# A change to a kernel

A Trainium2 kernel in raw Bass. Each change is traced through the code before it is run; then its result is given, and at the end why.

## The inputs

From the reference program:

~~~python
kernel_name = 'mk_xattn_ffn_d4_seqx_r4_1d71c7'
~~~

The reference program's inputs, by name, type and shape:

~~~text
x: float32 [8, 256, 256]
ctx_1024: float32 [8, 120, 256]
mask_BxS2x1_ff1: float32 [8, 120, 1]
mask_Bx1xSxS2_ik1: int32 [8, 1, 256, 120]
mask_BxS2_bk0: bool [8, 120]
mask_SxS2_bk1: bool [256, 120]
L0_xattn_Wk: float32 [256, 256]
L0_xattn_Wv: float32 [256, 256]
L0_xattn_Wq: float32 [256, 256]
L0_xattn_Wo: float32 [256, 256]
L0_ffn_W_in: float32 [2040, 256]
L0_ffn_b_in: float32 [2040]
L0_ffn_W_out: float32 [256, 2040]
L1_xattn_Wv: float32 [16, 16]
L1_xattn_Wk: float32 [16, 16]
L1_xattn_Wq: float32 [16, 16]
L1_ffn_w1: float32 [1024, 256]
L1_ffn_conv_w: float32 [1024, 1, 3]
L1_ffn_conv_b: float32 [1024]
L1_ffn_w2: float32 [256, 1024]
L2_xattn_wq: float32 [256, 256]
L2_xattn_bq: float32 [256]
L2_xattn_wk: float32 [256, 256]
L2_xattn_bk: float32 [256]
L2_xattn_wv: float32 [256, 256]
L2_xattn_bv: float32 [256]
L2_xattn_wo: float32 [256, 256]
L2_xattn_bo: float32 [256]
L2_ffn_w1_w: float32 [1024, 256]
L2_ffn_w1_s: float32 [1024]
L2_ffn_w2_w: float32 [1024, 256]
L2_ffn_w2_s: float32 [1024]
L2_ffn_h1_w: float32 [1024, 1024]
L2_ffn_h1_s: float32 [1024]
L2_ffn_h2_w: float32 [1024, 1024]
L2_ffn_h2_s: float32 [1024]
L2_ffn_w3_w: float32 [256, 1024]
L2_ffn_w3_s: float32 [256]
L3_xattn_Wqkv: float32 [256, 768]
L3_xattn_bqkv: float32 [768]
L3_xattn_Wo: float32 [256, 256]
L3_xattn_bo: float32 [256]
L3_ffn_Wg: float32 [256, 8]
L3_ffn_bg: float32 [8]
L3_ffn_W1: float32 [8, 256, 256]
L3_ffn_b1: float32 [8, 256]
L3_ffn_W2: float32 [8, 256, 256]
L3_ffn_b2: float32 [8, 256]
~~~

## The kernel

This version passes the check below. Parts that the changes do not touch are left out, as marked.

~~~python
from contextlib import ExitStack
import concourse.bass as bass
from concourse import mybir
F32 = mybir.dt.float32
BF16 = mybir.dt.bfloat16
F32R = mybir.dt.float32r
F16 = mybir.dt.float16
I32 = mybir.dt.int32
U8 = mybir.dt.uint8
ALU = mybir.AluOpType
ACT = mybir.ActivationFunctionType
AX = mybir.AxisListType
ds = bass.ds
B, S, D, SK = 8, 256, 256, 120
NT = B * S // 128
PAIRS = B // 2
TT = NT // PAIRS
TOK = TT * 128
K2 = D // 128
TREES, NODES = 8, 255
INNER, LEAVES = 127, 128
HID = 1024
HT = HID // 128
# ... lines 24 to 33 left out
SEEN = (2 * K2 + 2 * HT + 4) // PAIRS
# ... lines 35 to 48 left out
        self.first, self.last = (3, 10) if heads == 16 else (3, 25)
# ... lines 50 to 61 left out
L1X = Layer("l1x", 2, 1, 16, 1.0 / 16.0)
L2X = Layer("l2x", 4, 2, 16, 0.25)
L3X = Layer("l3x", 6, 3, 32, 8.0 ** -0.5).after(L2X)
LAYERS = (L1X, L2X, L3X)
class Signals:
    pass
def build(nc, a, out, phases=8):
# ... lines 69 to 77 left out
    def put(name, shape, dt, at=None):
        at = cursor if at is None else at
        t = nc.alloc_sbuf_tensor_at(name, shape, dt, offset=at[0])
        at[0] += size(shape, dt)
        assert at[0] <= limit, (name, at[0], limit)
        return t
# ... lines 84 to 87 left out
    m32 = put("m32", [128, TT, SK], I32)
    ident = put("ident", [128, 128], F32)
    identb = put("identb", [128, 128], BF16)
    ones = put("ones", [128, 128], F32)
# ... lines 92 to 98 left out
    veps = put("veps", [128, TT], F32)
    rstd = put("rstd", [128, TT], F32)
    nmean = put("nmean", [128, TT], F32)
    nmr = put("nmr", [128, TT], F32)
    mhalf = put("mhalf", [128, TT], F32)
    ceps = put("ceps", [128, TT], F32)
    tokm = put("tokm", [128, B], F32)
    negb = put("negb", [128, TREES], F32)
# ... lines 107 to 114 stand in the diff
    at = [r1]
    wkvo = put("wkvo", [128, K2, 512], F32, at)
    wqT0 = put("wqT0", [128, K2, D], F32, at)
    winT = put("winT", [128, K2, TREES * NODES], F32, at)
    woutT = put("woutT", [128, 2 * TREES, D], F32, at)
    end1 = at[0]
    at = [r1]
    wq3 = put("wq3", [128, K2, D], F32, at)
# ... lines 123 to 141 left out
    placei = put("placei", [128, NT], I32, at)
# ... lines 143 to 151 left out
    jtab = put("jtab", [1, 2, JOBS], I32, at)
# ... lines 153 to 183 left out
    yT = put("yT", [128, K2, TOK], F32, [at[0] - HT * TOK * 4])
# ... lines 185 to 200 left out
    seen = put("seen", [128, SEEN, HID], F32, at)
    seen_low = put("seen_low", [128, HID], I32, at)
# ... lines 203 to 284 left out
    jtok = put("jtok", [128, NO], I32, at)
    assert at[0] <= r5
    bank = [es.enter_context(nc.psum_tensor(f"bank{b}", [128, 512], F32)) for b in range(8)]
# ... lines 288 to 290 left out
    ld_x, ld_const, ld_l0, ld_in, ld_out_w, ld_l1, ld_l2, ld_h2, ld_l3 = (
        sem(n) for n in ("ld_x", "ld_const", "ld_l0", "ld_in", "ld_out_w", "ld_l1", "ld_l2", "ld_h2", "ld_l3"))
    ld_h1, w_copied = sem("ld_h1"), sem("w_copied")
    ld_x_rest, ld_l3x = sem("ld_x_rest"), sem("ld_l3x")
    ctx_ready, mask_ready = sem("ctx_ready"), sem("mask_ready")
    filled, wvo_ps, wvo_done, wsum, wsum_ps, wrcp, consts, bias_done = (
        sem(n) for n in ("filled", "wvo_ps", "wvo_done", "wsum", "wsum_ps", "wrcp", "consts", "bias_done"))
    ln_var, ln_rstd, xln_ready, xT_ps, xT_ready, res_done = (
        sem(n) for n in ("ln_var", "ln_rstd", "xln_ready", "xT_ps", "xT_ready", "res_done"))
# ... lines 300 to 302 left out
    Bf = Signals()
    Bf.logits, Bf.dec, Bf.act, Bf.cnt, Bf.msk, Bf.out = (
        sem("b_" + n) for n in ("logits", "dec", "act", "cnt", "msk", "out"))
    Ff = Signals()
    Ff.gate, Ff.silu, Ff.h0, Ff.p1, Ff.h1, Ff.p2, Ff.h2, Ff.out = (
        sem("f_" + n) for n in ("gate", "silu", "h0", "p1", "h1", "p2", "h2", "out"))
    Ff.xs, Ff.m0, Ff.g1, Ff.g2, Ff.down, Ff.yT, Ff.low, Ff.lowsum, Ff.long = (
        sem("f_" + n) for n in ("xs", "m0", "g1", "g2", "down", "yT", "low", "lowsum", "long"))
# ... lines 311 to 324 left out
    X = {}
    for L in (L1X, L2X):
# ... lines 327 to 332 left out
        if L is not L1X:
            s.oT, s.oTs, s.out, s.half, s.bo = (sem(L.name + "_" + n) for n in ("oT", "oTs", "out", "half", "bo"))
        X[L.name] = s
    X["l3x"] = X["l2x"]
# ... lines 337 to 344 left out
    LD_SEEN = 16 * SEEN
# ... lines 346 to 356 left out
    def _(sp):
# ... lines 358 to 360 left out
        sp.dma_start(ident[:], a["ident"]).then_inc(ld_const, 16)
# ... lines 362 to 384 left out
        for w, bd in (("bdq", bdq), ("bdk", bdk), ("bdv", bdv)):
            sp.dma_start(bd[:] if bd is not bdk else bd[:].rearrange("p h n -> p (h n)"), a[w]).then_inc(ld_l1, 16)
# ... lines 387 to 399 left out
        for i in range(PAIRS):
            if i >= 1:
                sp.wait_ge(Ff.low, i)
            for q in range(SEEN):
                sp.dma_start(seen[:, q, :], slices[SEEN * i + q]).then_inc(ld_h1, 16)
        for L in LAYERS:
            if phases <= L.phase:
                break
            s = X[L.name]
            if L is L3X:
# ... lines 410 to 414 left out
            sp.wait_ge(res_done, 4 * L.phase + 1)
            sp.wait_ge(wrcp, 1)
            if L is L3X:
                sp.dma_start(wg[:], kp(a["wg"])).then_inc(ld_l3, 16)
                sp.dma_start(bgB[:], a["bg"].partition_broadcast(128)).then_inc(ld_l3, 16)
            elif L is L1X:
# ... lines 421 to 426 left out
            with sp.Fori(0, PAIRS) as i:
                if L is not L3X:
# ... lines 429 to 434 left out
            if L is L2X and phases > 5:
                sp.wait_ge(mask_ready, 16 * 9)
                sp.wait_ge(res_done, 4 * 5 + 1)
                sp.dma_start(h2w[:], kp(w_in["h2T"])).then_inc(ld_h2, 16)
# ... lines 439 to 452 left out
        for j in range(NB):
            job_weights(j, sp.value_load(jtab[0:1, 1, j:j + 1], min_val=0, max_val=NE - 1))
        sp.wait_ge(Hf.sent, 16 * NT)
        for j in range(JOBS):
            if j >= NB:
                sp.wait_ge(Hf.out, j - NB + 1)
                job_weights(j, sp.value_load(jtab[0:1, 1, j:j + 1], min_val=0, max_val=NE - 1))
            job_rows(j, sp.value_load(jtab[0:1, 0, j:j + 1], min_val=0, max_val=NE * PLACES))
        for load, total in ((ld_x, 16), (ld_x_rest, 16), (ld_const, LD_CONST), (ld_l0, LD_L0), (ld_in, LD_IN), (ld_out_w, LD_OUT),
                            (ld_l1, LD_L1), (ld_l2, LD_L2), (mask_ready, (0, 16 * 5, 16 * 9)[sum(phases > q for q in (2, 4))]),
                            (w_copied, W_COPIED), (ld_h1, PAIRS * LD_SEEN + 64), (ld_h2, 16 if phases > 5 else 0),
# ... lines 464 to 473 left out
    def _(pool):
        pool.memset(mhalf[:], -0.5)
        pool.memset(ceps[:], LN_EPS)
        pool.memset(ones[:], 1.0)
        pool.memset(zeros[:], 0.0)
        pool.drain().then_inc(filled, 1)
        pool.sem_inc(res_done, 1)
        def rstd_of(n, shift=False, route=None):
            pool.wait_ge(ln_var, n)
            pool.tensor_tensor(veps[:], mv[:, :, 1], ceps[:], ALU.add)
            if route is not None:
# ... lines 485 to 489 left out
            if shift:
                pool.drain()
                if route is not None:
                    pool.tensor_copy(cells[:, TT * route:TT * route + TT, D + 3], rstd[:])
                last = pool.tensor_tensor(nmr[:], nmean[:], rstd[:], ALU.mult)
            last.then_inc(ln_rstd, 1)
        rstd_of(1)
        def add_bias(p, i):
            pool.wait_ge(xln_ready, 4 * p + i + 1)
# ... lines 499 to 505 stand in the diff
                    pool.tensor_tensor(rows(i), rows(i), boB[:, p // 2 - 2, :].unsqueeze(1).broadcast_to([128, TT, D]),
                                       ALU.add).then_inc(X["l2x"].bo, 1)
                if p == 2:
                    pool.wait_ge(xln_ready, 4 * p + i + 1)
                rstd_of(i + (4 * p + 2), p in (2, 4))
        pool.wait_ge(res_done, 4 * 6 + 1)
        pool.iota(acc[:, 0, :], pattern=[[PLACES // 128, NE]], base=0, channel_multiplier=0,
# ... lines 513 to 552 left out
    def _(dve):
# ... lines 554 to 572 left out
        def residual(i, half, ps):
            xs = x[:, ds(TT * i + 2 * half, 2), :].rearrange("p t d -> p (t d)")
            return dve.tensor_tensor(xs, xs, ps, ALU.add)
        def low_bits(i, q):
            dve.tensor_scalar(seen_low[:], seen[:, q, :].bitcast(I32), 0xFFF, None, ALU.bitwise_and)
            dve.drain()
            dve.tensor_reduce(lowmax[:, ds(i * SEEN + q, 1)], seen_low[:], AX.X, ALU.max)
        def split(hi, lo, v):
            dve.tensor_scalar(high[:].bitcast(I32), v.bitcast(I32), -4096, None, ALU.bitwise_and)
# ... lines 582 to 588 left out
        dve.tensor_copy(identb[:], ident[:])
        dve.tensor_copy(selm[:], ident[:, 0:SK])
# ... lines 591 to 595 left out
        def magnitudes(n, st):
            dve.wait_ge(ld_l1, LD_L1)
            dve.tensor_reduce(stage_sum[:, n:n + 1], st[:], AX.X, ALU.add, apply_absolute_value=True)
# ... lines 599 to 606 left out
            dve.drain()
        def ternary(n, st, q):
            dve.tensor_scalar(st[:], st[:], stage_ws[:, n:n + 1], MAGIC, ALU.mult, ALU.add)
            dve.drain()
            dve.tensor_scalar(st[:], st[:], MAGIC - 1, MAGIC + 1, ALU.max, ALU.min)
            dve.drain()
            dve.tensor_scalar(q[:].rearrange("p k n -> p (k n)"), st[:], MAGIC, None, ALU.subtract)
            if n == 1:
# ... lines 615 to 621 stand in the diff
                    dve.tensor_scalar(pvo[:, j, :], bank[j][0:SK, D:2 * D], tokm[0:SK, ds(i * 2 + j, 1)], None,
                                      ALU.mult).then_inc(A.pvo, 1)
                norm_rows(0, i)
                for j in range(2):
                    dve.wait_ge(A.g, i * 2 + (j + 1))
                    dve.tensor_copy(gS[:, j, :, :].rearrange("p k n -> p (k n)"), bank[j][:, :]).then_inc(A.gS, 1)
                for h in range(2):
                    dve.wait_ge(A.out, i * 2 + (h + 1))
                    residual(i, h, bank[4 + h][:, :])
                dve.drain().then_inc(res_done, 1)
        if phases > 1:
# ... lines 633 to 639 stand in the diff
                        dve.wait_ge(Bf.act, i * (2 * TREES) + (2 * p + c + 1))
# ... lines 641 to 647 stand in the diff
                    dve.tensor_scalar(dec0[0:INNER, p % 2, :], bank[2 + 2 * (p % 2)][0:INNER, :],
                                      negb[0:INNER, p:p + 1], None, ALU.is_gt).then_inc(Bf.dec, 1)
                    if p >= 1:
                        masked(p - 1)
                    if p == 2:
# ... lines 653 to 661 stand in the diff
                    for q in ((), (), (), (0, 1), (), (2, 3), (), (4, 5))[p]:
                        dve.drain()
                        if q == 0:
                            dve.wait_ge(ld_h1, i * LD_SEEN + LD_SEEN)
                        low_bits(i, q)
                dve.drain().then_inc(Ff.low, 1)
                masked(TREES - 1)
                dve.wait_ge(Bf.out, i + 1)
# ... lines 670 to 677 stand in the diff
            dve.drain()
            ln_stats(p, None)
        def logits_down(r):
            n, lg = ROUTES[r][1], (7, 2)[r]
            dve.wait_ge(Hf.lg, (PAIRS - 1, PAIRS)[r])
            dve.tensor_tensor(gl[:, 0:n, :], bank[lg][:, 0:n * NE].rearrange("p (t e) -> p t e", t=n),
                              bgB[:].unsqueeze(1).broadcast_to([128, n, NE]), ALU.add)
            dve.drain()
            dve.tensor_reduce(gmx[:, 0:n], gl[:, 0:n, :], AX.X, ALU.max)
# ... lines 687 to 689 left out
        def expert_choice(r):
# ... lines 691 to 694 left out
            dve.tensor_reduce(gmx[:, 0:n], gex[:, 0:n, :], AX.X, ALU.max)
            dve.tensor_reduce(gsum[:, 0:n], gex[:, 0:n, :], AX.X, ALU.add)
# ... lines 697 to 703 left out
            dve.tensor_reduce(gsum[:, 0:n], gv[:, 0:n, :], AX.X, ALU.max)
# ... lines 705 to 709 left out
            dve.tensor_reduce(ohsum[:], chosen.rearrange("p t e -> p e t"), AX.X, ALU.add)
            dve.drain()
            dve.tensor_tensor(acc[:, r + 1, :], acc[:, r, :], ohsum[:], ALU.add).then_inc(Hf.acc, 1)
        def places(r):
# ... lines 714 to 719 left out
            dve.tensor_reduce(placef[:, c], place[:, c, :], AX.X, ALU.add)
            dve.drain()
            dve.tensor_copy(placei[:, c], placef[:, c]).then_inc(Hf.place, 1)
        def attention(L):
            s, HG, dh, ph, n = X[L.name], L.hg, L.dh, L.phase, L.units
            K, Q = Kpad[L.name], Q2[L.name]
            rm = rm4 if HG == 4 else rm8
            w, hq = dh + 1, L.quarter
            first_mask = 16 * (5 if L is L2X else 1)
            dve.wait_ge(res_done, 4 * ph + 1)
# ... lines 730 to 736 stand in the diff
            for p in range(2):
                for b in range(2):
                    dve.memset(v2(L, b, p)[:, :, 0, dh:dh + 1], 1.0)
            def mask(k):
                dve.drain()
                if k >= 1:
                    dve.wait_ge(s.mt, TT * (L.c0 + k))
                if L is L3X:
# ... lines 745 to 750 left out
                else:
                    dve.wait_ge(mask_ready, first_mask + 16 * k)
                    for h in range(L.sets):
                        if L is L1X:
# ... lines 755 to 758 left out
            def value_rows(k):
                dve.wait_ge(s.vp, L.c0 + k + 1)
                ps = bank[7 if k else 4][0:SK, :].rearrange("p (b n) -> p b n", b=2)
                if L is L1X:
# ... lines 763 to 780 left out
            def low_queries(j, f):
                for g in (2 * f, 2 * f + 1):
# ... lines 783 to 785 left out
                    if L is L1X:
# ... lines 787 to 794 left out
            def maxima(j, m):
# ... lines 796 to 798 left out
                dve.tensor_reduce(MB[:, t, h0 // 8, SK + h0 % 8:SK + h0 % 8 + 4],
                                  b[:, 0:4 * SK].rearrange("p (h k) -> p h k", h=4), AX.X, ALU.max).then_inc(s.red, 1)
# ... lines 801 to 815 left out
            def consume(sg):
# ... lines 817 to 819 left out
                for t in range(2):
                    last = dve.tensor_reduce(pn[:, t, (sg % 2) * hq * w:(sg % 2 + 1) * hq * w]
                                             .rearrange("p (h d) -> p h d", h=hq), acc[:, t], AX.X, ALU.add)
                last.then_inc(s.pvc, 1)
            def normalise(sg):
# ... lines 825 to 828 left out
                if L is not L1X and i >= 1 and sg % 8 == 1:
# ... lines 830 to 835 left out
                if sg % 8 == 7:
                    if L is L1X:
                        dve.drain()
                        xs = x[:, TT * i:TT * i + TT, :]
                        dve.tensor_tensor(xs, xs, o[:], ALU.add).then_inc(res_done, 1)
# ... lines 841 to 848 left out
            def divide(sg):
                i, b, c0 = sg // 8, sg % 8 // 4, (sg % 4) * (D // 4)
                if L is not L1X and i >= 1 and sg % 8 == 0:
# ... lines 852 to 858 left out
                if sg % 8 == 7:
                    done = dve.drain()
                    if L is L1X:
                        xs = x[:, TT * i:TT * i + TT, :]
                        dve.tensor_tensor(xs, xs, o[:], ALU.add).then_inc(res_done, 1)
                    else:
                        done.then_inc(s.o, 1)
            def projected(i, h):
# ... lines 867 to 869 left out
                residual(i, h, bank[7][:, :]).then_inc(s.half if h == 0 else res_done, 1)
            mask(0)
            value_rows(0)
            for step in range(-n, PAIRS * n + L.projected[1] + 1):
                i, u = step // n, step % n
                ahead, after, before = 0 <= i + 1 < PAIRS, 0 <= i + 2 < PAIRS, 0 <= i - 1 < PAIRS
                if 0 <= step - 2 < PAIRS * n:
                    low_part(step - 2)
                sg, rest = (step - 3) // (n // 8) - 1, (step - 3) % (n // 8)
# ... lines 879 to 883 left out
                sl, rest = (step - 4) // (n // 8) - 1, (step - 4) % (n // 8)
# ... lines 885 to 900 left out
                if L is not L1X and before and u in L.projected:
                    projected(i - 1, L.projected.index(u))
                if 1 <= i + 2 <= PAIRS and u == L.stated:
                    dve.wait_ge(ln_rstd, 4 * ph + i + 2)
                    norm_stats(ph, i + 1)
                if L is L3X and i == PAIRS - 1:
# ... lines 907 to 920 left out
        if phases > 2:
            attention(L1X)
# ... lines 923 to 929 left out
        if phases > 3:
            dve.wait_ge(res_done, 4 * 3 + 1)
            dve.wait_ge(xln_ready, 4 * 3 + 1)
            def quantise_rows(i):
                dve.drain()
                dve.tensor_reduce(amax[:], xln[:], AX.X, ALU.max, apply_absolute_value=True)
# ... lines 936 to 944 left out
                for t in range(TT):
                    dve.tensor_scalar(dg[:, 0, t, :], ident[:], sdq[:, 0, t:t + 1], None, ALU.mult)
                dve.drain().then_inc(Df.xq, 1)
            def tap_weights(t):
                for j in range(3):
                    dve.tensor_scalar(taps[:, t, j, :], ident[:], cw[:, t, j:j + 1], None, ALU.mult)
# ... lines 951 to 966 left out
            def quantise_hidden(i):
                dve.wait_ge(Df.mt, i + 1)
                dve.tensor_reduce(amax[:], bank[7][:, :].rearrange("p (t n) -> p t n", t=TT), AX.X, ALU.max)
# ... lines 970 to 972 left out
                for t in range(TT):
                    dve.tensor_scalar(dg[:, 1, t, :], ident[:], qsc[:, 1, t:t + 1], None, ALU.mult)
# ... lines 975 to 982 left out
            def down_residual(i):
                dve.wait_ge(Df.out, i + 1)
                for t in range(TT):
                    xs = x[:, TT * i + t, :]
                    dve.scalar_tensor_tensor(out=xs, in0=bank[4 + t // 2][:, (t % 2) * D:(t % 2) * D + D],
                                             scalar=sdq[:, 1, t:t + 1], in1=xs, op0=ALU.mult, op1=ALU.add)
                dve.drain().then_inc(res_done, 1)
# ... lines 990 to 1010 left out
            for g in range(TILES3 + HT):
                i, t = g // HT, g % HT
                dve.drain()
                if g < TILES3:
                    if i == 0:
                        tap_weights(t)
                    dequantise(g)
                if 2 <= g < TILES3 + 2:
                    largest(g - 2)
                if t == 0 and i < PAIRS:
# ... lines 1021 to 1027 stand in the diff
                if t == 3 and i >= 1:
                    quantise_hidden(i - 1)
                if t >= 4 and i >= 1:
                    scaled_hidden(HT * (i - 1) + 2 * (t - 4))
                    scaled_hidden(HT * (i - 1) + 2 * (t - 4) + 1)
            down_residual(PAIRS - 1)
        if phases > 4:
            dve.wait_ge(ld_l2, LD_L2)
            dve.tensor_scalar(bias2[:, 2:6], bias2[:, 2:6], L2X.scale, None, ALU.mult)
            dve.tensor_scalar(bias2[:, 8:12], bias2[:, 8:12], L3X.scale, None, ALU.mult)
            dve.drain().then_inc(bias_done, 1)
            attention(L2X)
        if phases > 5:
            def split_inputs(n):
                dve.drain()
                dve.wait_ge(xT_ready, n)
                for k in range(K2):
# ... lines 1045 to 1052 stand in the diff
                                             scalar=s12[:, 1, t:t + 1], in1=raw[:, t % 2, :], op0=ALU.mult,
# ... lines 1054 to 1075 stand in the diff
            dve.wait_ge(Hf.cnt, 1)
            dve.tensor_tensor(counts[:], bank[0][0:1, 0:NE], starts[:], ALU.subtract)
            dve.drain()
            dve.tensor_scalar(counts[:], counts[:], 1.0 / 128, 63.5 / 128, ALU.mult, ALU.add)
            dve.drain()
            dve.tensor_scalar(counts[:], counts[:], MAGIC, None, ALU.add)
            dve.drain()
            dve.tensor_scalar(csum[:, 0, NE:], counts[:], MAGIC, None, ALU.subtract)
# ... lines 1084 to 1091 left out
            dve.tensor_reduce(jexp[:], past[:], AX.X, ALU.add)
            dve.drain()
            dve.tensor_reduce(jrowf[:, 0, :], pasts[:], AX.X, ALU.max)
# ... lines 1095 to 1135 left out
    @block.scalar
    def _(act):
        act.dma_start(anc_in[:], a["anc"].rearrange("p (c n) -> p c n", c=2)).then_inc(ld_const, 16)
        act.dma_start(sel_in[:], a["sel"].rearrange("p (h k) -> p h k", h=8)).then_inc(ld_const, 16)
        def evacuate_xT(n, first=6):
            act.wait_ge(xT_ps, n)
            act.activation(xT[:, 0, :], bank[first][:, :], ACT.Copy)
            act.activation(xT[:, 1, :], bank[first + 1][:, :], ACT.Copy)
# ... lines 1144 to 1150 stand in the diff
                                   scale=tokm[0:SK, ds(i * 2 + j, 1)]).then_inc(A.pk, 1)
                for j in range(2):
                    act.wait_ge(A.kvo, i * 2 + (j + 1))
                    act.activation(kvoS[:, j, :, :].rearrange("p k n -> p (k n)"), bank[2 + j][:, :],
                                   ACT.Copy).then_inc(A.kvoS, 1)
                evacuate_xT(i + 2)
# ... lines 1157 to 1163 stand in the diff
                        if c == 0:
                            act.wait_ge(Bf.dec, i * TREES + (p + 1))
                        if p >= 2:
# ... lines 1167 to 1173 stand in the diff
        def exponentials(r):
            n = ROUTES[r][1]
            act.wait_ge(Hf.gl, r + 1)
            act.activation(gex[:, 0:n, :], gl[:, 0:n, :], ACT.Exp).then_inc(Hf.gex, 1)
        def norm_rows(n):
            act.wait_ge(ln_rstd, n)
            act.wait_ge(xT_ps, n - 1)
            for t in range(TT):
# ... lines 1182 to 1184 left out
        def attention(L):
            s, ph, n = X[L.name], L.phase, L.units
            K, Q, M = Kpad[L.name], Q2[L.name], MBT[L.name]
            rm = rm4 if L.hg == 4 else rm8
            if L is not L1X:
                act.wait_ge(bias_done, 1)
            def keys(k):
# ... lines 1192 to 1194 left out
                for g in range(4):
                    ps = bank[(5 if k else 2) + g // 2][:, (g % 2) * 2 * SK:(g % 2) * 2 * SK + 2 * SK]
                    if L is L1X:
# ... lines 1198 to 1202 left out
            def high_queries(j, f):
                act.wait_ge(s.qp, 2 * (L.c0 + j) + f + 1)
                for g in (2 * f, 2 * f + 1):
                    src = slice(64 * (g % 2), 64 * (g % 2) + 64)
                    if L is L1X:
# ... lines 1208 to 1237 left out
            for step in range(-n, PAIRS * n + L.turned[1] + 1):
                i, u = step // n, step % n
                ahead, before = 0 <= i + 1 < PAIRS, 0 <= i - 1 < PAIRS
                if 0 <= step - 1 < PAIRS * n:
                    exponential(step - 1)
                if 0 <= step - 1 < PAIRS * n:
                    high_part(step - 1)
# ... lines 1245 to 1250 left out
                if L is not L1X and before and u in L.turned:
                    output_columns(i - 1, L.turned.index(u))
                if 1 <= i + 2 <= PAIRS and u == L.normed:
                    norm_rows(4 * ph + i + 3)
                if L is L3X and i == PAIRS - 1:
# ... lines 1256 to 1261 left out
                    if u in (15, 20):
                        evacuate_xT(4 * 7 + 2 + (15, 20).index(u), 5)
# ... lines 1264 to 1267 left out
                if 1 <= i + 2 <= PAIRS and u == L.columned:
                    evacuate_xT(4 * ph + i + 3, 5)
        if phases > 2:
            attention(L1X)
        if phases > 3:
# ... lines 1273 to 1306 left out
            for g in range(TILES3 + HT):
# ... lines 1308 to 1315 left out
                if t == 1 and i == PAIRS:
                    act.wait_ge(xT_ps, 4 * 3 + 5)
                    act.activation(xT[:, 0, :], bank[0][:, :], ACT.Copy)
                    act.activation(xT[:, 1, :], bank[1][:, :], ACT.Copy)
                    act.drain().then_inc(xT_ready, PAIRS)
                if t >= 4 and i >= 1:
                    rounded(HT * (i - 1) + 2 * (t - 4))
                    rounded(HT * (i - 1) + 2 * (t - 4) + 1)
# ... lines 1324 to 1330 stand in the diff
                        act.wait_ge(Ff.h0, i * HT + (t - 1))
                    act.activation(raw[:, t % 2, :], bank[2 * (t % 2)][:, :], ACT.Silu,
                                   scale=s12[:, 0, t:t + 1]).then_inc(Ff.silu, 1)
                for t in range(HT):
                    act.wait_ge(Ff.p1, i * HT + (t + 1))
                    if t < 2:
                        act.wait_ge(Ff.h0, i * HT + (HT - 1 + t))
                    else:
# ... lines 1339 to 1341 left out
                evacuate_xT(i + (4 * 5 + 2))
# ... lines 1343 to 1350 left out
                for c in range(K2):
                    act.wait_ge(Ff.down, i * K2 + (c + 1))
                    act.activation(yT[:, c, :], bank[4 + c][:, :], ACT.Copy, scale=s3c[:, c:c + 1]).then_inc(Ff.yT, 1)
# ... lines 1354 to 1369 left out
        if phases > 7:
            norm_rows(4 * 7 + 4)
            cell_rows(PAIRS - 1)
            evacuate_xT(4 * 7 + 4, 5)
# ... lines 1374 to 1380 left out
    def _(pe):
        def transpose_rows(n, first=6):
            pe.wait_ge(xln_ready, n)
            for k in range(K2):
                for t in range(TT):
                    last = pe.transpose(bank[first + k][:, t * 128:t * 128 + 128], xln[:, t, k * 128:k * 128 + 128],
                                        ident[:])
            last.then_inc(xT_ps, 1)
        def tok(t):
            return slice(t * 128, t * 128 + 128)
# ... lines 1391 to 1400 left out
        if phases > 0:
            for i in range(PAIRS):
                pe.wait_ge(res_done, i + 1)
# ... lines 1404 to 1422 left out
                pe.wait_ge(xT_ready, i + 1)
                for j in range(2):
                    pe.wait_ge(A.gS, i * 2 + (j + 1))
                    for q in range(2):
                        for k in range(K2):
                            last = pe.matmul(bank[4 + j][:, q * D:q * D + D], xT[:, k, tok(2 * j + q)],
                                             gS[:, j, k, :], start=(k == 0), stop=(k == K2 - 1))
                    last.then_inc(A.out, 1)
                transpose_rows(i + 2)
        if phases > 1:
# ... lines 1433 to 1442 stand in the diff
                    p = step
                    if p < TREES:
                        if p >= 2:
                            pe.wait_ge(Bf.act, i * (2 * TREES) + (2 * p - 2))
                        for c, n in ((0, INNER), (1, LEAVES)):
                            w0 = NODES * p + INNER * c
                            for k in range(K2):
                                last = pe.matmul(bank[2 + 2 * (p % 2) + c][0:n, :], winT[:, k, w0:w0 + n], xT[:, k, :],
                                                 start=(k == 0), stop=(k == K2 - 1))
                            last.then_inc(Bf.logits, 1)
                    p = step - 1
                    if 0 <= p < TREES:
                        pe.wait_ge(Bf.dec, i * TREES + (p + 1))
                        if p >= 1:
                            pe.wait_ge(Bf.msk, i * (2 * TREES) + 2 * p)
                        for c, n in ((0, INNER), (1, LEAVES)):
# ... lines 1459 to 1465 stand in the diff
                            for t in range(TT):
                                last = pe.matmul(bank[t // 2][:, (t % 2) * D:(t % 2) * D + D],
                                                 msk0[0:n, p % 2, c, tok(t)], woutT[0:n, 2 * p + c, :],
# ... lines 1469 to 1475 stand in the diff
                pe.wait_ge(ld_l3, LD_L3)
                pe.wait_ge(res_done, 4 * 6 + 1 + PAIRS - 1)
            b, c0 = (2, 0) if p == PAIRS - 1 else (7, TT * p)
            for t in range(TT):
                for k in range(K2):
                    last = pe.matmul(bank[b][:, (c0 + t) * NE:(c0 + t + 1) * NE], xT[:, k, tok(t)], wg[:, k, :],
                                     start=(k == 0), stop=(k == K2 - 1))
# ... lines 1483 to 1492 left out
        def attention(L):
            s, HG, dh, ph, w, n = X[L.name], L.hg, L.dh, L.phase, proj[L.name], L.units
            K, Q, M = Kpad[L.name], Q2[L.name], MBT[L.name]
            def keys(k):
                pe.wait_ge(ctx_ready, 16 * (4 * L.order - 3 + k))
                for g in range(4):
                    f = g // 2
                    for c in ((f,) if L is L1X else range(K2)):
                        lhs = bdk[:, g % 2, :] if L is L1X else w[1][:, c, g * 128:g * 128 + 128]
                        last = pe.matmul(bank[(5 if k else 2) + f][:, (g % 2) * 2 * SK:(g % 2) * 2 * SK + 2 * SK], lhs,
                                         ctxp[:, c, :], start=(L is L1X or c == 0), stop=(L is L1X or c == K2 - 1))
                last.then_inc(s.kp, 1)
            def values_in(k):
                if k >= 1:
                    pe.wait_ge(s.mbt, TT * (L.c0 + k))
                for b in range(2):
                    for f in range(K2):
                        ps = bank[7 if k else 4]
                        if L is L1X:
# ... lines 1512 to 1517 left out
            def queries(j, f):
                if f == 0:
                    pe.wait_ge(xT_ready, 4 * ph + j + 1)
                for k in ((f,) if L is L1X else range(K2)):
                    lhs = bdq[:] if L is L1X else w[0][:, k, f * 128:f * 128 + 128]
                    last = pe.matmul(bank[5 + f][:, :], lhs, xT[:, k, :], start=(L is L1X or k == 0),
                                     stop=(L is L1X or k == K2 - 1))
                last.then_inc(s.qp, 1)
            def approximate(j, m):
# ... lines 1527 to 1536 left out
                pe.matmul(ps, Q[j % 2][:, g, tok(t)], K[j % 2][:, 0, r0:r0 + 4, g, b * SK:b * SK + SK],
# ... lines 1538 to 1540 left out
            def transpose_maxima(j, t):
# ... lines 1542 to 1544 left out
                elif L is not L1X and j >= 2:
                    pe.wait_ge(res_done, 4 * ph + j)
# ... lines 1547 to 1594 left out
            def turn_output(i, k):
# ... lines 1596 to 1599 left out
                for t in range(TT):
                    last = pe.transpose(bank[7][:, tok(t)], o[:, t, k * 128:k * 128 + 128], ident[:])
                last.then_inc(s.oT, 1)
            def project(i, h):
                if h == 0:
                    pe.wait_ge(s.oTs, 2 * (L.c0 + i) + 2)
                else:
                    pe.wait_ge(s.half, L.c0 + i + 1)
                for t in range(2):
                    for k in range(K2):
                        last = pe.matmul(bank[7][:, t * D:t * D + D], oT[:, k, tok(2 * h + t)], w[3][:, k, :],
                                         start=(k == 0), stop=(k == K2 - 1))
                last.then_inc(s.out, 1)
# ... lines 1613 to 1619 stand in the diff
                i, u = step // n, step % n
                ahead, before = 0 <= i + 1 < PAIRS, 0 <= i - 1 < PAIRS
                if 0 <= step < PAIRS * n:
                    scores(step)
                if 0 <= step - 3 < PAIRS * n:
                    values(step - 3)
                if ahead and u in (0, 1):
                    queries(i + 1, u)
# ... lines 1628 to 1630 left out
                if L is not L1X and before and u in L.turned:
                    turn_output(i - 1, L.turned.index(u))
                if L is not L1X and before and u in L.projected:
# ... lines 1634 to 1636 left out
                if L is L3X and i == PAIRS - 1:
# ... lines 1638 to 1647 left out
                if 1 <= i + 2 <= PAIRS and u == L.columned:
                    if i + 2 < PAIRS:
                        pe.wait_ge(s.k32, L.c0 + i + 3)
                    transpose_rows(4 * ph + i + 3, 5)
        if phases > 2:
            attention(L1X)
        if phases > 3:
            def dequant_scales(i):
# ... lines 1656 to 1658 left out
                pe.matmul(bank[6][:, :], ones[:], dg[:, 0, :, :].rearrange("p t n -> p (t n)"), start=True,
# ... lines 1660 to 1668 left out
            def up(g):
# ... lines 1670 to 1674 left out
                for k in range(K2):
                    last = pe.matmul(bank[g % 2][:, :], w1q[:, k, tok(t)], xqT[:, i % 2, k, :], start=(k == 0),
# ... lines 1677 to 1687 left out
            def maxima(i):
# ... lines 1689 to 1691 left out
                for t in range(TT):
                    last = pe.transpose(bank[7][:, tok(t)], mrun[:, i % 2, tok(t)], ident[:])
                last.then_inc(Df.mt, 1)
            def hidden_scales(i):
                pe.wait_ge(Df.dgh, i + 1)
                pe.wait_ge(Df.sB, min(i + 3, PAIRS))
                pe.matmul(bank[6][:, :], ones[:], dg[:, 1, :, :].rearrange("p t n -> p (t n)"), start=True,
                          stop=True).then_inc(Df.qb, 1)
            def down(i):
                if i >= 1:
                    pe.wait_ge(res_done, 4 * 3 + 1 + i)
                for t in range(TT):
                    for k in range(HT):
                        if t == 0:
                            pe.wait_ge(Df.hq, i * HT + (k + 1))
                        last = pe.matmul(bank[4 + t // 2][:, (t % 2) * D:(t % 2) * D + D], hq[:, k, tok(t)],
                                         w2q[:, k, :], start=(k == 0), stop=(k == HT - 1))
                last.then_inc(Df.out, 1)
            pe.wait_ge(res_done, 4 * 3 + 1)
            pe.wait_ge(xT_ready, 4 * 3 + 1)
            dequant_scales(0)
            quantised_columns(0)
            for g in range(TILES3 + HT):
                i, t = g // HT, g % HT
                if g < TILES3:
# ... lines 1717 to 1723 stand in the diff
                    pe.wait_ge(Df.deq, TILES3)
                    for k in range(K2):
                        for q in range(TT):
                            last = pe.transpose(bank[k][:, tok(q)], xln[:, q, k * 128:k * 128 + 128], ident[:])
                    last.then_inc(xT_ps, PAIRS)
                if t == 3 and i >= 1:
                    maxima(i - 1)
                if t == 3 and i < PAIRS - 1:
# ... lines 1732 to 1740 left out
        def parts(ps, w, hi, lo, short, start, stop):
            if short:
                w, hi, lo = w.bitcast(F32R), hi.bitcast(F32R), lo.bitcast(F32R)
            pe.matmul(ps, w, hi, start=start, stop=False)
            return pe.matmul(ps, w, lo, start=False, stop=stop)
        def gates_and_first(i, short):
            for t in range(HT):
                if t >= 2:
                    pe.wait_ge(Ff.m0, i * HT + (t - 1))
                for n, wt in enumerate((f1, f2)):
                    for k in range(K2):
# ... lines 1752 to 1757 stand in the diff
                    pe.wait_ge(Ff.m0, i * HT + HT)
                if t >= 4:
                    pe.wait_ge(Ff.g1, i * HT + (t - 3))
                for k in range(HT):
                    if t == 0:
                        pe.wait_ge(Ff.h0, i * HT + (k + 1))
                    last = parts(bank[[4, 5, 0, 1][t % 4]][:, :], h1w[:, k, tok(t)], hah[:, k, :], hal[k][:],
                                 short, k == 0, k == HT - 1)
                last.then_inc(Ff.p1, 1)
        def second(i, short):
            for t in range(HT):
                if t >= 4:
                    pe.wait_ge(Ff.g2, i * HT + (t - 3))
                if t == 2:
                    pe.wait_ge(Ff.g1, i * HT + HT)
                for k in range(HT):
                    if t == 0:
                        pe.wait_ge(Ff.h1, i * HT + (k + 1))
                    last = parts(bank[[2, 3, 0, 1][t % 4]][:, :], h2w[:, k, tok(t)], hb[:, k, :], hbl[:, k, :],
                                 short, k == 0, k == HT - 1)
                last.then_inc(Ff.p2, 1)
            for k in range(HT):
                for c in range(K2):
                    if c == 0:
                        pe.wait_ge(Ff.h2, i * HT + (k + 1))
                    last = parts(bank[4 + c][:, :], f3[:, k, c * 128:c * 128 + 128], hah[:, k, :], hal[k][:],
                                 short, k == 0, k == HT - 1)
                    if k == HT - 1:
                        last.then_inc(Ff.down, 1)
# ... lines 1787 to 1816 stand in the diff
        def job_transposes(j):
            pe.wait_ge(Hf.norm, j + 1)
            if j >= 2:
                pe.wait_ge(Hf.xT, j - 1)
            for k in range(K2):
                last = pe.transpose(bank[4 + j % 2][:, tok(k)], jxln[:, j % NB, k * 128:k * 128 + 128], ident[:])
            last.then_inc(Hf.xt, 1)
        def job_up(j):
# ... lines 1825 to 1827 left out
            for f in range(K2):
                for k in range(K2):
                    last = pe.matmul(bank[j % 2][:, tok(f)], jw[:, j % NB, W1 + k * D + f * 128:W1 + k * D + f * 128 + 128], jxT[:, j % 3, k, :],
# ... lines 1831 to 1855 left out
def constants():
# ... lines 1857 to 1876 left out
    return {"ident": np.eye(128, dtype=np.float32), "anc": anc.reshape(128, -1), "sel": sel.reshape(128, -1),
            "tgt": tgt, "rm4": rm4, "rm8": rm8,
            "rev": np.broadcast_to(np.arange(NE, 0, -1, dtype=np.float32), (128, NE)).copy()}
def layout(v):
# ... lines 1881 to 1893 left out
    b_in = f["L0_ffn_b_in"].reshape(TREES, NODES)
    bin2 = np.zeros((128, TREES, 2), b_in.dtype)
# ... lines 1896 to 1937 left out
~~~

## The check

Each version is built for the chip and then run in the instruction-level simulator with its race detector on. The run must end, and the outputs must be finite and agree with the reference within bounds. A version can fail by a data race, a semaphore race, a deadlock, NaN or inf, wrong values, a read of memory that it has not written, or a refusal by the build. The simulator fills memory that was never written with NaN and refuses most reads of bytes that still belong to an earlier tile. The race detector takes semaphore waits and drains, with what follows from them, as order. Queue order serves between TensorE's matmuls and transposes, except in the row-tile case below; on another engine it does not order a compute instruction's write after an earlier compute instruction's read, whatever the distance. It also counts as data races, when nothing orders them, two engines on one PSUM bank and 32-partition quadrant, reads included; two matmuls from different row tiles of one tiling mode into one bank and quadrant; and two Pool instructions in which different Q7 cores both read or both write the same 16 partitions, the cores being counted from each operand's start partition. A wait on an engine's compute instruction covers its earlier compute instructions. Most reads of SBUF or PSUM bytes last written under another tensor's name are refused, padding included.

## Change 1, to the kernel above

~~~diff
--- before.py
+++ after.py
@@ -107,8 +107,8 @@
     bin2 = put("bin2", [128, TREES, 2], F32)
     tgt = put("tgt", [128, 2], F32)
     lowmax = put("lowmax", [128, SEEN * PAIRS], F32)
-    lowall = put("lowall", [128, 2], F32)
-    longw = put("longw", [128, 2], I32)
+    lowall = put("lowall", [128, 1], F32)
+    longw = put("longw", [128, 1], I32)
     anc = put("anc", [128, 2, 128], BF16)
     zeros = put("zeros", [128, CELL], F32)
     r1 = cursor[0]
@@ -499,7 +499,7 @@
             pool.tensor_tensor(rows(i), rows(i), boB[:, p // 2 - 2, :].unsqueeze(1).broadcast_to([128, TT, D]),
                                ALU.add).then_inc(X["l2x"].bo, 1)
         for p in range(6):
-            with pool.Fori(0, PAIRS) as i:
+            for i in range(PAIRS):
                 if p == 4:
                     pool.wait_ge(ld_l2, LD_L2)
                     pool.wait_ge(xln_ready, 4 * p + i + 1)
@@ -615,7 +615,7 @@
                 dve.drain().then_inc(wrcp, 1)
         if phases > 0:
             dve.wait_ge(ld_x_rest, 16)
-            with dve.Fori(0, PAIRS) as i:
+            for i in range(PAIRS):
                 norm_stats(0, i)
                 for j in range(2):
                     dve.wait_ge(A.pk, i * 2 + (j + 1))
@@ -633,7 +633,7 @@
             dve.wait_ge(ld_in, LD_IN)
             dve.tensor_scalar(negb[0:INNER, :], bin2[0:INNER, :, 0], -1.0, None, ALU.mult)
             dve.drain()
-            with dve.Fori(0, PAIRS) as i:
+            for i in range(PAIRS):
                 def masked(p):
                     dve.wait_ge(Bf.cnt, i * TREES + (p + 1))
                     for c, n in ((0, INNER), (1, LEAVES)):
@@ -641,7 +641,7 @@
                         dve.scalar_tensor_tensor(out=msk0[0:n, p % 2, c, :], in0=bank[6 + c][0:n, :],
                                                  scalar=tgt[0:n, c:c + 1], in1=act0[0:n, p % 2, c, :],
                                                  op0=ALU.is_equal, op1=ALU.mult).then_inc(Bf.msk, 1)
-                with dve.If(i == 2):
+                if i == 2:
                     weight_scales()
                 for p in range(TREES):
                     dve.wait_ge(Bf.logits, i * (2 * TREES) + (2 * p + 1))
@@ -653,9 +653,9 @@
                         norm_stats(1, i)
                     if p in (4, 6):
                         n, st, q = ((0, stage_w1, w1q), (1, stage_w2, w2q))[p // 2 - 2]
-                        with dve.If(i == 1):
+                        if i == 1:
                             magnitudes(n, st)
-                        with dve.If(i == 2 + n):
+                        if i == 2 + n:
                             ternary(n, st, q)
                     if p == 3:
                         norm_rows(1, i)
@@ -670,8 +670,7 @@
                 for h in range(2):
                     residual(i, h, bank[h][:, :])
                 dve.drain().then_inc(res_done, 1)
-            dve.tensor_reduce(lowall[:, 0:1], lowmax[:, 0:2 * K2 + HT], AX.X, ALU.max)
-            dve.tensor_reduce(lowall[:, 1:2], lowmax[:, 2 * K2 + HT:SEEN * PAIRS], AX.X, ALU.max)
+            dve.tensor_reduce(lowall[:], lowmax[:], AX.X, ALU.max)
             dve.drain().then_inc(Ff.low, 1)
         def route_stats(p):
             dve.wait_ge(ln_rstd, 4 * 7 + p)
@@ -730,7 +729,7 @@
             if L is L2X:
                 dve.wait_ge(ld_l2, LD_L2)
                 dve.wait_ge(Ff.lowsum, 1)
-                dve.tensor_copy(longw[:], bank[7][:, 0:2]).then_inc(Ff.long, 1)
+                dve.tensor_copy(longw[:], bank[7][:, 0:1]).then_inc(Ff.long, 1)
             for p in range(2):
                 dve.memset(V2[p][:], 0.0)
             dve.drain()
@@ -1021,7 +1020,7 @@
                     next_stats(i)
                 if t == 1 and i < PAIRS:
                     next_rows(i)
-                if t == 1 and i >= 2:
+                if t == 2 and i >= 2:
                     down_residual(i - 2)
                 if t == 2 and i < PAIRS - 1:
                     quantise_rows(i + 1)
@@ -1045,8 +1044,13 @@
                     if k:
                         dve.drain()
                     split(xhi[:, k, :], xlo[:, k, :], xT[:, k, :]).then_inc(Ff.xs, 1)
+            def down_residual(i):
+                for h in range(2):
+                    dve.wait_ge(Ff.out, i * 2 + (h + 1))
+                    residual(i, h, bank[6 + h][:, :])
+                dve.drain().then_inc(res_done, 1)
             split_inputs(4 * 5 + 1)
-            with dve.Fori(0, PAIRS) as i:
+            for i in range(PAIRS):
                 for t in range(HT):
                     dve.wait_ge(Ff.silu, i * HT + (t + 1))
                     dve.scalar_tensor_tensor(out=raw[:, t % 2, :], in0=bank[2 * (t % 2) + 1][:, :],
@@ -1054,22 +1058,21 @@
                                              op1=ALU.mult).then_inc(Ff.m0, 1)
                     dve.drain()
                     split(hah[:, t, :], hal[t][:], raw[:, t % 2, :]).then_inc(Ff.h0, 1)
+                    if t == 2 and i >= 1:
+                        down_residual(i - 1)
                 norm_stats(5, i)
                 norm_rows(5, i)
                 for t in range(HT):
                     dve.drain()
                     dve.wait_ge(Ff.g1, i * HT + (t + 1))
                     split(hb[:, t, :], hbl[:, t, :], raw[:, t % 2, :]).then_inc(Ff.h1, 1)
-                with dve.If(i < PAIRS - 1):
+                if i < PAIRS - 1:
                     split_inputs(i + (4 * 5 + 2))
                 for t in range(HT):
                     dve.drain()
                     dve.wait_ge(Ff.g2, i * HT + (t + 1))
                     split(hah[:, t, :], hal[t][:], raw[:, t % 2, :]).then_inc(Ff.h2, 1)
-                for h in range(2):
-                    dve.wait_ge(Ff.out, i * 2 + (h + 1))
-                    residual(i, h, bank[6 + h][:, :])
-                dve.drain().then_inc(res_done, 1)
+            down_residual(PAIRS - 1)
         if phases > 6:
             attention(L3X)
         def job_table():
@@ -1144,7 +1147,7 @@
             act.drain().then_inc(xT_ready, 1)
         evacuate_xT(1)
         if phases > 0:
-            with act.Fori(0, PAIRS) as i:
+            for i in range(PAIRS):
                 for j in range(2):
                     act.wait_ge(A.kv, i * 2 + (j + 1))
                     act.activation(pk[:, j, :], bank[j][0:SK, 0:D], ACT.Silu,
@@ -1157,7 +1160,7 @@
         for w, copy in w_in.items():
             act.dma_start(copy, a[w]).then_inc(w_copied, 16)
         if phases > 1:
-            with act.Fori(0, PAIRS) as i:
+            for i in range(PAIRS):
                 for p in range(TREES):
                     for c, n in ((0, INNER), (1, LEAVES)):
                         act.wait_ge(Bf.logits, i * (2 * TREES) + (2 * p + c + 1))
@@ -1167,7 +1170,7 @@
                             act.wait_ge(Bf.msk, i * (2 * TREES) + (2 * p - 2))
                         act.activation(act0[0:n, p % 2, c, :], bank[2 + 2 * (p % 2) + c][0:n, :], ACT.Silu,
                                        bias=bin2[0:n, p, c:c + 1]).then_inc(Bf.act, 1)
-                evacuate_xT(i + (4 * 1 + 2))
+                evacuate_xT(i + (4 * 1 + 2), 2)
         def cell_rows(i):
             act.wait_ge(res_done, 4 * 6 + 1 + i + 1)
             act.activation(cells[:, TT * i:TT * i + TT, 0:D], x[:, TT * i:TT * i + TT, :], ACT.Copy).then_inc(Hf.cells, 1)
@@ -1324,7 +1327,7 @@
         if phases > 4:
             attention(L2X)
         if phases > 5:
-            with act.Fori(0, PAIRS) as i:
+            for i in range(PAIRS):
                 for t in range(HT):
                     act.wait_ge(Ff.gate, i * HT + (t + 1))
                     if t >= 2:
@@ -1433,10 +1436,11 @@
             pe.wait_ge(consts, 1)
             pe.wait_ge(ld_in, LD_IN)
             pe.wait_ge(ld_out_w, LD_OUT)
-            with pe.Fori(0, PAIRS) as i:
-                pe.wait_ge(res_done, i + (4 + 1))
+            for i in range(PAIRS):
+                if i == 0:
+                    pe.wait_ge(res_done, 4 + 1)
                 pe.wait_ge(xT_ready, i + (4 + 1))
-                with pe.If(i == 2):
+                if i == 2:
                     pe.wait_ge(wsum, 1)
                     pe.matmul(bank[6][:, 0:2], ones[:], stage_sum[:], start=True, stop=True).then_inc(wsum_ps, 1)
                 for step in range(TREES + 2):
@@ -1459,7 +1463,12 @@
                             last = pe.matmul(bank[6 + c][0:n, :], anc[0:INNER, c, 0:n], dec0[0:INNER, p % 2, :],
                                              start=True, stop=True)
                         last.then_inc(Bf.cnt, 1)
+                    if step == TREES:
+                        pe.wait_ge(Bf.act, i * (2 * TREES) + (2 * TREES - 2))
+                        transpose_rows(i + (4 + 2), 2)
                     p = step - 2
+                    if p == 0 and i >= 1:
+                        pe.wait_ge(res_done, i + (4 + 1))
                     if 0 <= p < TREES:
                         for c, n in ((0, INNER), (1, LEAVES)):
                             pe.wait_ge(Bf.msk, i * (2 * TREES) + (2 * p + c + 1))
@@ -1469,7 +1478,6 @@
                                                  start=(p == 0 and c == 0 and t % 2 == 0),
                                                  stop=(p == TREES - 1 and c == 1), skip_group_check=True)
                 last.then_inc(Bf.out, 1)
-                transpose_rows(i + (4 + 2))
         def gate_logits(p):
             pe.wait_ge(xT_ready, 4 * 7 + p + 1)
             if p == 0:
@@ -1613,7 +1621,7 @@
             pe.wait_ge(res_done, 4 * ph + 1)
             if L is L2X:
                 pe.wait_ge(Ff.low, PAIRS + 1)
-                pe.matmul(bank[7][:, 0:2], ones[:], lowall[:], start=True, stop=True).then_inc(Ff.lowsum, 1)
+                pe.matmul(bank[7][:, 0:1], ones[:], lowall[:], start=True, stop=True).then_inc(Ff.lowsum, 1)
             keys(0)
             values_in(0)
             for step in range(-n, PAIRS * n + L.projected[1] + 1):
@@ -1717,7 +1725,7 @@
                     up(g)
                 if 1 <= g <= TILES3:
                     conv(g - 1)
-                if t == 0 and i >= 2:
+                if t == 1 and i >= 2:
                     down(i - 2)
                 if g == TILES3:
                     pe.wait_ge(xln_ready, 4 * 3 + 5)
@@ -1752,6 +1760,8 @@
                         last = parts(bank[2 * (t % 2) + n][:, :], wt[:, k, tok(t)], xhi[:, k, :], xlo[:, k, :],
                                      short, k == 0, k == K2 - 1)
                 last.then_inc(Ff.gate, 1)
+                if t == 1 and i >= 1:
+                    turn_down(i - 1)
             pe.wait_ge(res_done, i + (4 * 5 + 1))
             for t in range(HT):
                 if t == 2:
@@ -1787,30 +1797,28 @@
         if phases > 5:
             pe.wait_ge(ld_h1, PAIRS * LD_SEEN + 64)
             pe.wait_ge(Ff.long, 1)
-            long12 = pe.value_load(longw[0:1, 0:1])
-            long2 = pe.value_load(longw[0:1, 1:2])
-            with pe.Fori(0, PAIRS) as i:
-                pe.wait_ge(Ff.xs, i * K2 + K2)
-                with pe.If(long12 == 0):
-                    gates_and_first(i, True)
-                with pe.If(long12 != 0):
-                    gates_and_first(i, False)
-                transpose_rows(i + (4 * 5 + 2))
-                pe.wait_ge(ld_h2, 16)
-                with pe.If(long2 == 0):
-                    second(i, True)
-                with pe.If(long2 != 0):
-                    second(i, False)
-                pe.wait_ge(xT_ready, i + (4 * 5 + 2))
-                pe.wait_ge(Ff.yT, i * K2 + 1)
-                for c in range(K2):
-                    if c == 1:
-                        pe.wait_ge(Ff.yT, i * K2 + 2)
-                    for t in range(TT):
-                        last = pe.transpose(bank[6 + t // 2][:, (t % 2) * D + c * 128:(t % 2) * D + c * 128 + 128],
-                                            yT[:, c, tok(t)], ident[:])
-                        if c == 1 and t % 2:
-                            last.then_inc(Ff.out, 1)
+            long = pe.value_load(longw[0:1, 0:1])
+            def turn_down(i):
+                pe.wait_ge(xT_ready, 4 * 5 + 2 + i)
+                pe.wait_ge(Ff.yT, (i + 1) * K2)
+                for h in range(2):
+                    for t in (2 * h, 2 * h + 1):
+                        for c in range(K2):
+                            last = pe.transpose(bank[6 + h][:, (t % 2) * D + c * 128:(t % 2) * D + c * 128 + 128],
+                                                yT[:, c, tok(t)], ident[:])
+                    last.then_inc(Ff.out, 1)
+            def all_pairs(short):
+                for i in range(PAIRS):
+                    pe.wait_ge(Ff.xs, i * K2 + K2)
+                    gates_and_first(i, short)
+                    transpose_rows(i + (4 * 5 + 2))
+                    pe.wait_ge(ld_h2, 16)
+                    second(i, short)
+                turn_down(PAIRS - 1)
+            with pe.If(long != 0):
+                all_pairs(False)
+            with pe.If(long == 0):
+                all_pairs(True)
         if phases > 6:
             pe.wait_ge(ld_l3x, LD_L3X)
             attention(L3X)
~~~

### Trace

1. Hunks in order.
 - `lowall`, `longw` shrink from `[128, 2]` to `[128, 1]`.
 - Pool `Fori` over pairs becomes a Python loop.
 - DVE phases 0 and 1: unrolled, `dve.If` becomes `if`.
 - One `tensor_reduce` of all of `lowmax`.
 - `longw` copied from one column of bank 7.
 - Phase 3: `down_residual(i - 2)` goes from t = 1 to t = 2 on DVE.
 - Phase 5 DVE: `down_residual(i - 1)` after t = 2 of the next pair, banks 6 and 7, `Ff.out`, `res_done`.
 - Act: three loops unrolled, and `evacuate_xT(i + 6, 2)` in phase 1 reads banks 2 and 3.
 - PE phase 1: `res_done` wait moved to step 2 for i >= 1, `transpose_rows(i + 6, 2)` at step 8, behind `Bf.act`.
 - PE L2X: one-column matmul into bank 7.
 - PE phase 3: `down(i - 2)` at t = 1.
 - PE phase 5: `turn_down`, one `long`, `all_pairs` in two `If` blocks.

2. Low-bit words. SEEN = (4 + 16 + 4) // 4 = 6, so `lowmax` has 24 columns. `low_bits` covers columns 6i + q, q 0 to 5, i 0 to 3: all 24 written. `lowall[:]` is [128, 1], the matmul writes bank 7 column 0 under `Ff.lowsum`, the copy writes `longw[:]`, and `value_load(longw[0:1, 0:1])` follows `Ff.long`. All bytes read are written. One flag for both weight groups only picks the long path more often. Closed.

3. Unrolling. Counts such as `i * TREES + (p + 1)` keep their values with integer i. Magnitudes run at i = 1, `weight_scales` at i = 2, ternary at i = 2 and 3, as before. The second `down_residual` on DVE is defined after the phase 3 calls, so it rebinds nothing too soon. Closed.

4. Phase 3. At i = 2, t = 1, PE issues `down(0)`; its `hq` comes from t = 4..7 of i = 1. DVE reads the result at t = 2 through `Df.out`. Is `hq` overwritten early? Its next writes are at t >= 4, after DVE's `Df.out` wait. `down(1)` at i = 3 waits `res_done` 14, given by `down_residual(0)` at i = 2. No cycle appears.

5. Phase 5, pair 1. PE runs gates t = 0 (banks 0, 1) and t = 1 (banks 2, 3), then `turn_down(0)`: `xT_ready` >= 22 and `Ff.yT` >= 2, both from pair 0. It writes banks 6, 7. DVE after t = 2 waits `Ff.out` 1, 2 and raises `res_done` to 22. PE then meets `wait_ge(res_done, i + 21)` = 22. No deadlock. `transpose_rows(23)` rewrites banks 6, 7 only after `xln_ready` 23, which DVE raises in `norm_rows` after the residual. Banks 4, 5 are rewritten after the `yT` wait. Pair 3 ends in `turn_down(3)` (`xT_ready` 25, `Ff.yT` 8) and `down_residual(3)`: `res_done` 25.

6. Could `hah` be overwritten while `down` of the previous pair reads it, now that DVE no longer waits for `Ff.out` there? DVE's first write in pair 1 follows `Ff.silu`, which follows `Ff.gate`, a PE increment after those matmuls. Covered. `yT` lies over an 8 x 512 x 4 = 16384-byte range whose owner is left out; if `hb` or `hbl` owns it, the next write follows `Ff.g1`, hence `turn_down`. The owner cannot be settled, and the verdict does not use it.

7. Phase 1 inside a pair, i = 0. At step 8 PE has waited `Bf.dec` 8 and `Bf.act` 14. The 14th is p = 6, c = 1, so Act has finished bank 3; DVE's bank 2 read for p = 6 is covered by `Bf.dec`. Tree 7 uses banks 4, 5. `xln_ready` 6 comes from `norm_rows(1, 0)` at p = 3. So the transposes into banks 2, 3 are safe on entry. `xT` is last read at step 7 and Act overwrites it after `xT_ps`. Closed.

8. Exit into the next pair. Act reads banks 2, 3 in `evacuate_xT(6, 2)`, then raises `xT_ready` to 6. PE pair 1 begins with `wait_ge(xT_ready, 6)`, before step 0 writes banks 2, 3. Banks 0, 1 are first rewritten at step 2, behind `wait_ge(res_done, 6)`. Banks 6, 7 were last read by `masked(7)`, covered by `Bf.msk` at step 9. Pairs 1 to 3 are safe on entry.

9. Exit of the last pair, i = 3. PE step 8 runs `transpose_rows(9, 2)`; Act runs `evacuate_xT(9, 2)`, reading `bank[2]` and `bank[3]`, then `xT_ready` 9. No pair 4 waits for it. PE goes on to `attention(L1X)`: after its definitions stand `pe.wait_ge(res_done, 4 * ph + 1)` = 9, then `keys(0)`. With k = 0 it writes `bank[(5 if k else 2) + f]`, f 0 and 1: banks 2 and 3, 128 output partitions, all quadrants. The wait inside is `ctx_ready` >= 16 * (4 - 3 + 0) = 16.

10. Does `res_done` 9 cover Act's evacuation? DVE raises it after `masked(7)`, `wait_ge(Bf.out, 4)` and two residuals. `masked` waits `Bf.act`, whose last increment (64) is Act's tree 7, issued before the evacuation. `Bf.out` is PE's own increment. A wait on an engine's compute instruction covers its earlier compute instructions, not later ones, so neither reaches the evacuation. The `xT_ready` 9 wait stands in `queries(0, 0)`, reached in the step loop, after `keys(0)` and `values_in(0)`.

11. Could `ctx_ready` carry the order? It counts DMA increments; the issuing lines are left out. The printed SP waits ahead of the layer loads are `Ff.low` 1 to 3, `res_done` 9 and `wrcp`, none of which follows the evacuation. No printed line links that semaphore to `xT_ready`. Before the change the last transposes sat in banks 6, 7. The first attention writes there are bank 6 in `queries(0, 1)`, after the `xT_ready` wait; that protection does not extend to banks 2, 3.

12. Consequence. The Act reads of banks 2, 3 and the PE writes of `keys(0)` have no printed order. The Trainium skill's PSUM page says TensorE writes and ScalarE accesses to one bank and quadrant must be kept apart by semaphores, since the hardware does not arbitrate. Typical timing may let Act finish first, but the check demands order through waits.

13. Weighing. The shrunk words, phase 3 and the phase 5 semaphores close, apart from the unseen owner under `yT`. The `keys(0)` hazard is met first, at the phase 1 to phase 2 handover, and needs only the missing order. The counts still agree, so a hang is unlikely. The remaining doubt is the left-out source of `ctx_ready`. The forecast is a data race between Act's `evacuate_xT(9, 2)` and PE's `keys(0)` on banks 2 and 3.

Verdict before the run: it fails with a data race (chance of passing: 17 in 100).

### Result

The version failed with a data race.

~~~text
PsumBankConflict: PSUM bank conflict (core 0): PE WRITE(bank2) and the earlier Activation READ(bank2) both use PSUM bank 2, partitions 0-31, and nothing orders them: the earlier instruction is Activation instruction #104 and engine PE is only synchronized with Activation instructions through #103.
Prior Instruction I-6273 : ACT Activation wait:S[xT_ps]>=9 out=[dt.float32@xT_51_set:[[1024, 128], [1, 512]]] in=[dt.float32@bank2_set:[[512, 128], [1, 512]], 0, 1, 0] func=ActivationFunctionType.Copy 
Current Instruction I-9927 :  PE Matmult wait:S[ctx_ready]>=16 out=[dt.float32@bank2_set:[[512, 128], [1, 240]]] in=[dt.float32@ctxp_52_set:[[480, 128], [1, 240]], dt.float32@bdk_115_set:[[256, 128], [1, 128]]] start_tensor_calc=True stop_tensor_calc=True tile_size=(128, 128) tile_position=(0, 0) 
~~~

## Trying a fix

Steps 9 and 10 of the trace found this fault: Activation #104, I-6273, is the bank 2 read of `evacuate_xT(9, 2)`, and I-9927, waiting only on `ctx_ready` 16, is the first matmul of `keys(0)`. PE's view ends at #103. `xT_ready` 9 must precede `keys(0)`, which covers bank 3 too.

~~~diff
--- before.py
+++ after.py
@@ -1620,4 +1620,6 @@
                 last.then_inc(s.out, 1)
             pe.wait_ge(res_done, 4 * ph + 1)
+            if L is L1X:
+                pe.wait_ge(xT_ready, 4 * ph + 1)
             if L is L2X:
                 pe.wait_ge(Ff.low, PAIRS + 1)
~~~

`xT_ready` 9 comes from a drain after both Act copies, so banks 2 and 3 are free before `keys(0)`. Those copies need only PE's transposes, issued before the wait, and `queries(0, 0)` already waits for the same count, so no cycle arises. The later handovers use banks 0 and 1 or 6 and 7. The remaining risk is a hidden second fault in phase 3, where Act's `rounded` waits are left out, or under `yT`; both seem less likely than a pass. Chance of passing: 80 in 100.

The patched version passed the check.

The run confirms that `xT_ready` 9 orders both bank reads before `keys(0)`; the patched version was not run on a chip. It cures the fault and gives up only the overlap of `keys(0)` and `values_in(0)` with the evacuation; the end of PE's phase 1 would serve too. The forecast's "later handovers use banks 0 and 1 or 6 and 7" omits the attention exits, `transpose_rows(4 * ph + i + 3, 5)`: banks 5 and 6.

## Why change 1 failed

The deciding rule, in the check and in the Trainium skill's PSUM page, is that two engines on one bank and quadrant need ordering. Before the change the last evacuation used banks 6 and 7, and the `xT_ready` wait in `queries(0, 0)` came before the bank 6 write. That page reports a hardware error and wrong read data when accesses overlap, so a chip is exposed; whether they would overlap in time was not run.

The trace in hindsight. The forecast was right. Steps 9 and 10 decided it, and they hold. Step 11 left open whether `ctx_ready` carried the order; the message settles that it does not. Step 6 left open the unprinted owner under `yT`, and step 4's answer on `hq` rests on writers whose lines are left out; the patched version keeps those lines and the checker reports nothing there. Step 12's remark that Act may finish first is a guess, not run.

To carry over. When a transpose and its evacuation move to other PSUM banks, follow the last trip out of the loop: find the next phase's first access to those banks from another engine, read or write, and check that a wait before it covers the evacuation, as the next trip's `xT_ready` wait does inside the loop.
